# First full kernel: batch-normalised graph convolution, residual layer norm, adjacency-gated attention and second layer norm in fp32

A Trainium2 kernel in Tile, reviewed for correctness before it was run.

## The reference

~~~python
import numpy as np
import jax
import jax.numpy as jnp
def _softmax(x, axis=-1):
    return jax.nn.softmax(x, axis=axis)
def _gelu(x):
    return jax.nn.gelu(x, approximate=True)
def _silu(x):
    return jax.nn.silu(x)
def _sigmoid(x):
    return jax.nn.sigmoid(x)
def _layernorm(x, axis=-1, eps=1e-5):
    m = jnp.mean(x, axis=axis, keepdims=True)
    v = jnp.var(x, axis=axis, keepdims=True)
    return (x - m) / jnp.sqrt(v + eps)
def _scatter_add(tgt, idx, src, axis=0):
    return tgt.at[idx].add(src)
def _segment_sum(src, seg, n):
    return jax.ops.segment_sum(src, seg, n)
kernel_name = 'mk_adj_resnorm_d2_adj_256_a046ff'
def setup_inputs(seed: int = 0):
    np.random.seed(seed)
    _w = jnp.asarray
    def _rec_inputs():
        import jax
        import jax.numpy as jnp
        _gk = jax.random.key(seed)
        x = -0.0003929 + 0.9999 * jax.random.normal(jax.random.fold_in(_gk, 1), (16, 1024, 256), jnp.float32)
        _w = (1.0 + jnp.arange(1024, dtype=jnp.float32)) ** -0.5
        _w = _w / _w.mean()
        _pij = jnp.clip(0.03125 * _w[:, None] * _w[None, :], 0.0, 1.0)
        _a = jax.random.uniform(jax.random.fold_in(_gk, 2), (1024, 1024)) < _pij
        _a = jnp.logical_or(_a, jnp.swapaxes(_a, -1, -2))
        _a = jnp.logical_or(_a, jnp.eye(1024, dtype=bool))
        _af = _a.astype(jnp.float32)
        _af = _af * jax.random.uniform(jax.random.fold_in(_gk, 3), (1024, 1024), jnp.float32, 0.05, 1)
        adj = _af
        return x, adj
    x, adj = _rec_inputs()
    def _L0_gnn_setup():
        import jax, jax.numpy as jnp
        import numpy as np
        EPS = 1e-05
        def _batchnorm(x, gamma, beta):
            mu = jnp.mean(x, axis=0)
            var = jnp.var(x, axis=0)
            return (x - mu) * jax.lax.rsqrt(var + EPS) * gamma + beta
        key = jax.random.key(seed)
        ks = jax.random.split(key, 4)
        b, n, d, h, o = (32, 2048, 256, 512, 256)
        features = jax.random.normal(ks[0], (b, n, d), dtype=jnp.float32)
        A = jax.random.uniform(ks[1], (n, n), dtype=jnp.float32)
        lim1 = float(np.sqrt(6.0 / (d + h)))
        W1 = jax.random.uniform(ks[2], (h, d), minval=-lim1, maxval=lim1, dtype=jnp.float32)
        b1 = jnp.zeros((h,), jnp.float32)
        lim2 = float(np.sqrt(6.0 / (h + o)))
        W2 = jax.random.uniform(ks[3], (o, h), minval=-lim2, maxval=lim2, dtype=jnp.float32)
        b2 = jnp.zeros((o,), jnp.float32)
        g1 = jnp.ones((h,), jnp.float32)
        be1 = jnp.zeros((h,), jnp.float32)
        g2 = jnp.ones((o,), jnp.float32)
        be2 = jnp.zeros((o,), jnp.float32)
        return {'features': features, 'A': A, 'W1': W1, 'b1': b1, 'g1': g1, 'be1': be1, 'W2': W2, 'b2': b2, 'g2': g2, 'be2': be2}
    _L0_gnn_all = _L0_gnn_setup()
    _L0_gnn_in = {k: v for k, v in _L0_gnn_all.items() if k in ('W1', 'b1', 'g1', 'be1', 'W2', 'b2', 'g2', 'be2', )}
    del _L0_gnn_all
    def _L1_gnn_setup():
        import jax, jax.numpy as jnp
        import numpy as np
        HEADS = 4
        key = jax.random.key(seed)
        k1, k2, k3 = jax.random.split(key, 3)
        B, N, C = (16, 1024, 256)
        x = jax.random.normal(k1, (B, N, C), dtype=jnp.float32)
        para = jnp.ones((1, C, 32, 32), dtype=jnp.float32)
        adj = jax.random.normal(k2, (N, N), dtype=jnp.float32)
        kv_w = jax.random.normal(k3, (C, 2 * C), dtype=jnp.float32) * 0.02
        return {'x': x, 'para': para, 'adj': adj, 'kv_w': kv_w}
    _L1_gnn_all = _L1_gnn_setup()
    _L1_gnn_in = {k: v for k, v in _L1_gnn_all.items() if k in ('para', 'kv_w', )}
    del _L1_gnn_all
    return {
        "x": x,
        "adj": adj,
        "L0_gnn_W1": _L0_gnn_in["W1"],
        "L0_gnn_b1": _L0_gnn_in["b1"],
        "L0_gnn_g1": _L0_gnn_in["g1"],
        "L0_gnn_be1": _L0_gnn_in["be1"],
        "L0_gnn_W2": _L0_gnn_in["W2"],
        "L0_gnn_b2": _L0_gnn_in["b2"],
        "L0_gnn_g2": _L0_gnn_in["g2"],
        "L0_gnn_be2": _L0_gnn_in["be2"],
        "L1_gnn_para": _L1_gnn_in["para"],
        "L1_gnn_kv_w": _L1_gnn_in["kv_w"],
    }
def reference(x, adj, L0_gnn_W1, L0_gnn_b1, L0_gnn_g1, L0_gnn_be1, L0_gnn_W2, L0_gnn_b2, L0_gnn_g2, L0_gnn_be2, L1_gnn_para, L1_gnn_kv_w):
    import jax
    import jax.numpy as jnp
    def _L0_gnn_ref(features, A, W1, b1, g1, be1, W2, b2, g2, be2):
        import jax, jax.numpy as jnp
        import numpy as np
        EPS = 1e-05
        def _batchnorm(x, gamma, beta):
            mu = jnp.mean(x, axis=0)
            var = jnp.var(x, axis=0)
            return (x - mu) * jax.lax.rsqrt(var + EPS) * gamma + beta
        b, n, d = features.shape
        A_norm = A + jnp.eye(n, dtype=A.dtype)
        deg = jnp.sum(A_norm, axis=0) + jnp.sum(A_norm, axis=1) - jnp.diagonal(A_norm)
        dinv = jax.lax.rsqrt(deg)
        A_hat = A_norm * dinv[:, None] * dinv[None, :]
        agg = jnp.einsum('nm,bmd->bnd', A_hat, features)
        x = agg.reshape(-1, d)
        h = jax.nn.relu(_batchnorm(x @ W1.T + b1, g1, be1))
        out = h @ W2.T + b2
        out = _batchnorm(out, g2, be2)
        return out.reshape(b, n, -1)
    def _L1_gnn_ref(x, para, adj, kv_w):
        import jax, jax.numpy as jnp
        import numpy as np
        HEADS = 4
        B, N, C = x.shape
        h = HEADS
        hd = C // h
        fea = jnp.transpose(x, (0, 2, 1))
        c_adj = jnp.mean(fea, axis=1)
        diff = c_adj[:, None, :] - c_adj[:, :, None]
        A = jnp.abs(jnp.abs(jax.nn.sigmoid(diff) - 0.5) - 0.5) * 2.0
        A_s = (A + jnp.transpose(A, (0, 2, 1))) * 0.5
        Wg = adj[None, :, :] * A_s
        g = jnp.einsum('bcn,bnm->bcm', fea, Wg)
        g = jax.nn.relu(g * para.reshape(1, C, N))
        q = jnp.transpose(g, (0, 2, 1)).reshape(B, N, h, hd).transpose(0, 2, 1, 3)
        kv = (x @ kv_w).reshape(B, N, 2, h, hd).transpose(2, 0, 3, 1, 4)
        k, v = (kv[0], kv[1])
        scale = (1.0 + 1e-06) / (np.sqrt(hd) + 1e-06)
        attn = jax.nn.softmax(jnp.einsum('bhnd,bhmd->bhnm', q, k) * scale, axis=-1)
        out = jnp.einsum('bhnm,bhmd->bhnd', attn, v)
        return out.transpose(0, 2, 1, 3).reshape(B, N, C)
    x = _layernorm(x + _L0_gnn_ref(x, adj, L0_gnn_W1, L0_gnn_b1, L0_gnn_g1, L0_gnn_be1, L0_gnn_W2, L0_gnn_b2, L0_gnn_g2, L0_gnn_be2), axis=-1)
    x = _layernorm(x + _L1_gnn_ref(x, L1_gnn_para, adj, L1_gnn_kv_w), axis=-1)
    return x
~~~

## The kernel

A first version; none has passed the check yet.

The kernel computes both layers in one launch under a manual schedule. It builds the transposed normalised adjacency once, keeps all sixteen aggregated batches in SBUF, and runs the hidden matmul twice: once for batch statistics and once for the values. The second-layer input goes through DRAM. Attention then runs as a software pipeline over (batch, row block, head), with the next batch's layer norm and gated adjacency spread between the units as small pieces.

~~~python
from contextlib import ExitStack
import concourse.bass as bass
import concourse.tile as tile
from concourse import mybir
from concourse.bass import ts
from concourse.masks import make_identity
from concourse._compat import with_exitstack
F32 = mybir.dt.float32
AF = mybir.ActivationFunctionType
OP = mybir.AluOpType
AX = mybir.AxisListType
PSUM = bass.MemoryType.PSUM
DRAM = bass.MemoryType.DRAM
P = 128
EPS = 1e-5
HEADS = 4
@with_exitstack
def gnn_norm_attention_kernel(
    ctx: ExitStack,
    tc: tile.TileContext,
    x: bass.AP,
    adj: bass.AP,
    W1: bass.AP,
    b1: bass.AP,
    g1: bass.AP,
    be1: bass.AP,
    W2: bass.AP,
    b2: bass.AP,
    g2: bass.AP,
    be2: bass.AP,
    para: bass.AP,
    kv_w: bass.AP,
    out: bass.AP,
):
    nc = tc.nc
    B, N, C = x.shape
    H = W1.shape[0]
    NT = N // P
    CT = C // P
    HT = H // P
    FB = 512
    NH = N // FB
    HD = C // HEADS
    scale = (1.0 + 1e-6) / (HD**0.5 + 1e-6)
    const = ctx.enter_context(tc.tile_pool(name="const", bufs=1))
    dram = ctx.enter_context(tc.tile_pool(name="dram", bufs=1, space=DRAM))
    ctx.enter_context(tc.manual_schedule())
    ident = const.tile([P, P], F32, name="ident")
    make_identity(nc, ident)
    ones = const.tile([P, 1], F32, name="ones")
    nc.vector.memset(ones, 1.0)
    mhalf = const.tile([P, NT], F32, name="mhalf")
    nc.vector.memset(mhalf, -0.5)
    def rsqrt(dst, src, add):
        n = src.shape[1]
        if add:
            nc.gpsimd.tensor_scalar(dst, src, add, None, op0=OP.add)
            src = dst
        nc.gpsimd.tensor_tensor(dst, src, mhalf[:, :n], OP.pow)
    def load_vec(src, n, name):
        t = const.tile([P, n], F32, name=name)
        with nc.allow_non_contiguous_dma(reason="a few hundred numbers"):
            nc.sync.dma_start(t, src.rearrange("(c p) -> p c", p=P))
        return t
    yT_dram = [dram.tile([P, CT, N], F32, name=f"yT{b}") for b in range(B)]
    s2 = const.tile([P, CT], F32, name="s2")
    t2 = const.tile([P, CT], F32, name="t2")
    with ExitStack() as l0:
        w0 = l0.enter_context(tc.tile_pool(name="w0", bufs=1))
        aggp = l0.enter_context(tc.tile_pool(name="aggp", bufs=B))
        W1T = w0.tile([P, CT, H], F32, name="W1T")
        W2T = w0.tile([P, HT, C], F32, name="W2T")
        st1 = w0.tile([P, HT, B * NH, 6], F32, name="st1")
        st2 = w0.tile([P, CT, B * NH, 6], F32, name="st2")
        aggT = []
        def bn_affine(st, n, g, be, bias, s, t, add_bias, name):
            mv = w0.tile([P, n, 2], F32, name=f"mv_{name}")
            for c in range(n):
                nc.vector.bn_aggr(mv[:, c, :], st[:, c].rearrange("p k s -> p (k s)"))
            mu = w0.tile([P, n], F32, name=f"mu_{name}")
            if add_bias:
                nc.vector.tensor_add(mu, mv[:, :, 0], bias)
                nc.vector.tensor_sub(mu, bias, mu)
            else:
                nc.vector.tensor_scalar_mul(mu, mv[:, :, 0], -1.0)
            var = w0.tile([P, n], F32, name=f"var_{name}")
            nc.vector.tensor_copy(var, mv[:, :, 1])
            rs = w0.tile([P, n], F32, name=f"rs_{name}")
            rsqrt(rs, var, EPS)
            nc.vector.tensor_mul(s, rs, g)
            nc.vector.tensor_mul(mu, mu, s)
            nc.vector.tensor_add(t, mu, be)
        with ExitStack() as ph1:
            ahp = ph1.enter_context(tc.tile_pool(name="ahp", bufs=1))
            xp = ph1.enter_context(tc.tile_pool(name="xp", bufs=2))
            ps = ph1.enter_context(tc.tile_pool(name="ps1", bufs=4, space=PSUM))
            adj_r = adj.rearrange("(c p) m -> p c m", p=P)
            A = []
            for i in range(0, NT, 2):
                t = aggp.tile([P, CT, N], F32, tag="agg", name=f"A{i}")
                nc.sync.dma_start(t, adj_r[:, i : i + 2, :])
                A += [t[:, 0, :], t[:, 1, :]]
            xts = {}
            def load_x(b):
                if b < B:
                    xts[b] = xp.tile([P, NT, C], F32, tag="x", name=f"x{b}")
                    nc.sync.dma_start(xts[b], x[b].rearrange("(c p) d -> p c d", p=P))
            w1n = xp.tile([P, HT, C], F32, tag="w1n", bufs=1, name="w1n")
            nc.sync.dma_start(w1n, W1.rearrange("(c p) d -> p c d", p=P))
            w2n = xp.tile([P, CT, H], F32, tag="w2n", bufs=1, name="w2n")
            nc.sync.dma_start(w2n, W2.rearrange("(c p) d -> p c d", p=P))
            load_x(0)
            b1t, g1t, be1t = (load_vec(v, HT, n) for v, n in ((b1, "b1t"), (g1, "g1t"), (be1, "be1t")))
            b2t, g2t, be2t = (load_vec(v, CT, n) for v, n in ((b2, "b2t"), (g2, "g2t"), (be2, "be2t")))
            load_x(1)
            deg = w0.tile([P, NT], F32, name="deg")
            diag = w0.tile([P, NT], F32, name="diag")
            scr = w0.tile([P, P], F32, name="scr")
            for i in range(NT):
                blk = A[i][:, ts(i, P)]
                nc.vector.tensor_add(blk, blk, ident)
                nc.vector.tensor_reduce(deg[:, i : i + 1], A[i], AX.X, OP.add)
                nc.vector.scalar_tensor_tensor(
                    scr, blk, 1.0, ident, op0=OP.mult, op1=OP.mult, accum_out=diag[:, i : i + 1]
                )
            for c in range(HT):
                p = ps.tile([P, FB], F32, tag="a", name="pw1")
                for k in range(CT):
                    nc.tensor.transpose(p[:, ts(k, P)], w1n[:, c, ts(k, P)], ident)
                nc.scalar.copy(W1T[:, :, ts(c, P)], p[:, :C].rearrange("p (k f) -> p k f", k=CT))
            for c in range(CT):
                p = ps.tile([P, FB], F32, tag="a", name="pw2")
                for k in range(HT):
                    nc.tensor.transpose(p[:, ts(k, P)], w2n[:, c, ts(k, P)], ident)
                nc.scalar.copy(W2T[:, :, ts(c, P)], p.rearrange("p (k f) -> p k f", k=HT))
            pd = ps.tile([P, FB], F32, tag="a", name="pd")
            for j in range(NT):
                for i in range(NT):
                    nc.tensor.matmul(
                        pd[:, j : j + 1], A[i][:, ts(j, P)], ones, start=(i == 0), stop=(i == NT - 1)
                    )
            nc.vector.tensor_add(deg, deg, pd[:, :NT])
            nc.vector.tensor_sub(deg, deg, diag)
            dinv = w0.tile([P, NT], F32, name="dinv")
            rsqrt(dinv, deg, 0.0)
            AhT = ahp.tile([P, NT, N], F32, name="AhT")
            for i in range(NT):
                nc.vector.tensor_scalar_mul(A[i], A[i], dinv[:, i : i + 1])
            for j in range(NT):
                for h in range(NH):
                    p = ps.tile([P, FB], F32, tag="a", name="pat")
                    for k in range(FB // P):
                        i = h * (FB // P) + k
                        nc.tensor.transpose(p[:, ts(k, P)], A[i][:, ts(j, P)], ident)
                    if h % 2:
                        nc.vector.tensor_scalar_mul(AhT[:, j, ts(h, FB)], p, dinv[:, j : j + 1])
                    else:
                        nc.scalar.mul(AhT[:, j, ts(h, FB)], p, dinv[:, j : j + 1])
            def aggregate(b):
                aggT.append(aggp.tile([P, CT, N], F32, tag="agg", name=f"agg{b}"))
                for c in range(CT):
                    for h in range(NH):
                        p = ps.tile([P, FB], F32, tag="a", name="pa")
                        for k in range(NT):
                            nc.tensor.matmul(
                                p,
                                xts[b][:, k, ts(c, P)],
                                AhT[:, k, ts(h, FB)],
                                start=(k == 0),
                                stop=(k == NT - 1),
                            )
                        nc.scalar.copy(aggT[b][:, c, ts(h, FB)], p)
                load_x(b + 2)
            def hidden(pool, b, h, f):
                p = pool.tile([P, FB], F32, tag="h", name="ph")
                for k in range(CT):
                    nc.tensor.matmul(
                        p,
                        W1T[:, k, ts(f, P)],
                        aggT[b][:, k, ts(h, FB)],
                        start=(k == 0),
                        stop=(k == CT - 1),
                    )
                return p
            for b in range(B + 1):
                if b < B:
                    aggregate(b)
                if b > 0:
                    for h in range(NH):
                        for f in range(HT):
                            p = hidden(ps, b - 1, h, f)
                            nc.vector.bn_stats(st1[:, f, (b - 1) * NH + h, :], p)
        s1 = w0.tile([P, HT], F32, name="s1")
        t1 = w0.tile([P, HT], F32, name="t1")
        bn_affine(st1, HT, g1t, be1t, b1t, s1, t1, True, "bn1")
        with ExitStack() as ph2:
            hp = ph2.enter_context(tc.tile_pool(name="hp", bufs=2))
            yp = ph2.enter_context(tc.tile_pool(name="yp", bufs=3))
            ps = ph2.enter_context(tc.tile_pool(name="ps2", bufs=4, space=PSUM))
            units = [(b, h) for b in range(B) for h in range(NH)]
            hT = {}
            def first(u):
                b, h = units[u]
                hT[u] = hp.tile([P, HT, FB], F32, tag="hT", name=f"hT{u}")
                for f in range(HT):
                    p = hidden(ps, b, h, f)
                    nc.scalar.activation(
                        hT[u][:, f, :], p, AF.Relu, bias=t1[:, f : f + 1], scale=s1[:, f : f + 1]
                    )
            def second(u):
                b, h = units[u]
                y = yp.tile([P, CT, FB], F32, tag="y", name=f"y{u}")
                for c in range(CT):
                    p = ps.tile([P, FB], F32, tag="a", name="po")
                    for k in range(HT):
                        nc.tensor.matmul(
                            p, W2T[:, k, ts(c, P)], hT[u][:, k, :], start=(k == 0), stop=(k == HT - 1)
                        )
                    nc.vector.tensor_scalar(y[:, c, :], p, b2t[:, c : c + 1], None, op0=OP.add)
                    nc.vector.bn_stats(st2[:, c, b * NH + h, :], y[:, c, :])
                nc.sync.dma_start(yT_dram[b][:, :, ts(h, FB)], y)
            for u in range(len(units) + 1):
                if u < len(units):
                    first(u)
                if u > 0:
                    second(u - 1)
        bn_affine(st2, CT, g2t, be2t, None, s2, t2, False, "bn2")
    w = ctx.enter_context(tc.tile_pool(name="w", bufs=1))
    one = ctx.enter_context(tc.tile_pool(name="one", bufs=1))
    two = ctx.enter_context(tc.tile_pool(name="two", bufs=2))
    wgp = ctx.enter_context(tc.tile_pool(name="wgp", bufs=NT))
    sm = ctx.enter_context(tc.tile_pool(name="sm", bufs=4))
    ps_s = ctx.enter_context(tc.tile_pool(name="ps_s", bufs=2, space=PSUM))
    ps_t = ctx.enter_context(tc.tile_pool(name="ps_t", bufs=2, space=PSUM))
    ps_o = ctx.enter_context(tc.tile_pool(name="ps_o", bufs=2, space=PSUM))
    yts, xrs, x1s, x1Ts, css, crows, mvs = {}, {}, {}, {}, {}, {}, {}
    wgs, tmps = {}, {}
    kTs, qTs, vs = {}, {}, {}
    def load(b):
        yts[b] = one.tile([P, CT, N], F32, tag="yt", name=f"yt{b}")
        nc.sync.dma_start(yts[b], yT_dram[b])
        xrs[b] = one.tile([P, NT, C], F32, tag="xr", name=f"xr{b}")
        nc.sync.dma_start(xrs[b], x[b].rearrange("(c p) d -> p c d", p=P))
    load(0)
    adj_sb = w.tile([P, NT, N], F32, name="adj_sb")
    for i in range(0, NT, 2):
        nc.sync.dma_start(
            adj_sb[:, i : i + 2, :], adj[i * P : (i + 2) * P, :].rearrange("(c p) m -> p c m", p=P)
        )
    kvw = w.tile([P, CT, 2 * C], F32, name="kvw")
    nc.sync.dma_start(kvw, kv_w.rearrange("(c p) f -> p c f", p=P))
    para_sb = w.tile([P, CT, N], F32, name="para_sb")
    nc.sync.dma_start(para_sb, para.rearrange("o (c p) h w -> p c (o h w)", p=P))
    def ln_stats(r, name):
        st = sm.tile([P, 6], F32, tag="st", name=f"st_{name}")
        nc.vector.bn_stats(st, r)
        mv = sm.tile([P, 2], F32, tag="mv", name=f"mv_{name}")
        nc.vector.bn_aggr(mv, st)
        rs = sm.tile([P, 1], F32, tag="rs", name=f"rs_{name}")
        rsqrt(rs, mv[:, 1:2], EPS)
        return mv, rs
    def ln_apply(dst, r, mv, rs):
        nc.vector.tensor_scalar(dst, r, mv[:, 0:1], rs, op0=OP.subtract, op1=OP.mult)
    def bn2(b):
        for c in range(CT):
            nc.vector.tensor_scalar(
                yts[b][:, c, :], yts[b][:, c, :], s2[:, c : c + 1], t2[:, c : c + 1], op0=OP.mult, op1=OP.add
            )
        x1s[b] = two.tile([P, NT, C], F32, tag="x1", name=f"x1_{b}")
        x1Ts[b] = one.tile([P, CT, N], F32, tag="x1T", name=f"x1T_{b}")
        css[b] = two.tile([P, NT], F32, tag="cs", name=f"cs_{b}")
    def ln1_a(b, j):
        p = ps_t.tile([P, FB], F32, tag="t", name="py")
        for c in range(CT):
            nc.tensor.transpose(p[:, ts(c, P)], yts[b][:, c, ts(j, P)], ident)
        nc.vector.tensor_add(x1s[b][:, j, :], p[:, :C], xrs[b][:, j, :])
        mvs[b, j] = ln_stats(x1s[b][:, j, :], f"a{b}_{j}")
    def ln1_b(b, j):
        r = x1s[b][:, j, :]
        ln_apply(r, r, *mvs.pop((b, j)))
        nc.vector.tensor_reduce(css[b][:, j : j + 1], r, AX.X, OP.add)
    def x1_t(b, j):
        p = ps_t.tile([P, FB], F32, tag="t", name="px")
        for c in range(CT):
            nc.tensor.transpose(p[:, ts(c, P)], x1s[b][:, j, ts(c, P)], ident)
        nc.scalar.copy(x1Ts[b][:, :, ts(j, P)], p[:, :C].rearrange("p (c n) -> p c n", c=CT))
    def crow(b):
        nc.vector.tensor_scalar_mul(css[b], css[b], 1.0 / C)
        crows[b] = one.tile([P, N], F32, tag="crow", name=f"crow_{b}")
        for h in range(NH):
            p = ps_t.tile([P, FB], F32, tag="t", name="pc")
            for k in range(FB // P):
                j = h * (FB // P) + k
                nc.tensor.transpose(p[:, ts(k, P)], css[b][:, j : j + 1].to_broadcast([P, P]), ident)
            nc.scalar.copy(crows[b][:, ts(h, FB)], p)
    def wg_a(b, i):
        t = two.tile([P, N], F32, tag="tmp", name=f"tmp_{b}_{i}")
        tmps[b, i] = t
        nc.scalar.activation(t, crows[b], AF.Abs, bias=css[b][:, i : i + 1], scale=-1.0)
        nc.scalar.activation(t, t, AF.Tanh, scale=-0.5)
    def wg_b(b, i):
        wgs[b, i] = wgp.tile([P, N], F32, tag="wg", name=f"wg_{b}_{i}")
        nc.vector.scalar_tensor_tensor(
            wgs[b, i], tmps.pop((b, i)), 1.0, adj_sb[:, i, :], op0=OP.add, op1=OP.mult
        )
    def before(b):
        at = {}
        def put(u, f, *a):
            at.setdefault(u, []).append((f, a))
        put(2, bn2, b)
        for j in range(NT):
            put(j + 3, ln1_a, b, j)
            put(j + 4, ln1_b, b, j)
            put(j + 5, x1_t, b, j)
        put(NT + 5, crow, b)
        if b + 1 < B:
            put(NT + 5, load, b + 1)
        for i in range(NT):
            put(NT + 7 + 2 * i, wg_a, b, i)
            put(NT + 8 + 2 * i, wg_b, b, i)
        return at
    def qkv(b):
        kT = one.tile([P, CT, N], F32, tag="kT", name=f"kT_{b}")
        v = two.tile([P, NT, C], F32, tag="v", name=f"v_{b}")
        qT = one.tile([P, CT, N], F32, tag="qT", name=f"qT_{b}")
        kTs[b], vs[b], qTs[b] = kT, v, qT
        for c in range(CT):
            for h in range(NH):
                p = ps_t.tile([P, FB], F32, tag="t", name="pk")
                for k in range(CT):
                    nc.tensor.matmul(
                        p, kvw[:, k, ts(c, P)], x1Ts[b][:, k, ts(h, FB)], start=(k == 0), stop=(k == CT - 1)
                    )
                nc.scalar.copy(kT[:, c, ts(h, FB)], p)
        for j in range(0, NT, 2):
            p = ps_t.tile([P, FB], F32, tag="t", name="pv")
            for a in range(2):
                for k in range(CT):
                    nc.tensor.matmul(
                        p[:, ts(a, C)],
                        x1Ts[b][:, k, ts(j + a, P)],
                        kvw[:, k, C:],
                        start=(k == 0),
                        stop=(k == CT - 1),
                    )
            nc.scalar.copy(v[:, j : j + 2, :], p.rearrange("p (a c) -> p a c", a=2))
        for c in range(CT):
            for h in range(NH):
                p = ps_t.tile([P, FB], F32, tag="t", name="pg")
                for k in range(NT):
                    nc.tensor.matmul(
                        p,
                        x1s[b][:, k, ts(c, P)],
                        wgs[b, k][:, ts(h, FB)],
                        start=(k == 0),
                        stop=(k == NT - 1),
                    )
                qs = qT[:, c, ts(h, FB)]
                nc.vector.tensor_mul(qs, p, para_sb[:, c, ts(h, FB)])
                nc.vector.tensor_scalar(qs, qs, 0.0, scale, op0=OP.max, op1=OP.mult)
    units = [(b, i, h) for b in range(B) for i in range(NT) for h in range(HEADS)]
    S, E, ET, NM, DEN, O, R = {}, {}, {}, {}, {}, {}, {}
    def scores(u):
        b, i, h = units[u]
        p0 = (h % 2) * HD
        S[u] = ps_s.tile([P, N], F32, tag="s", name=f"s{u}")
        for m in range(NH):
            nc.tensor.matmul(
                S[u][:, ts(m, FB)],
                qTs[b][p0 : p0 + HD, h // 2, ts(i, P)],
                kTs[b][p0 : p0 + HD, h // 2, ts(m, FB)],
                start=True,
                stop=True,
            )
        NM[u] = sm.tile([P, 1], F32, tag="nm", name=f"nm{u}")
        nc.vector.reduce_max(NM[u], S[u], AX.X, negate=True)
    def exps(u):
        b, i, h = units[u]
        if h == 0:
            DEN[b, i] = sm.tile([P, HEADS], F32, tag="den", name=f"den{u}")
        E[u] = two.tile([P, N], F32, tag="e", name=f"e{u}")
        nc.scalar.activation(
            E[u], S.pop(u), AF.Exp, bias=NM.pop(u), scale=1.0, accum_out=DEN[b, i][:, h : h + 1]
        )
    def transpose_e(u):
        ET[u] = two.tile([P, N], F32, tag="et", name=f"et{u}")
        for m in range(NH):
            p = ps_t.tile([P, FB], F32, tag="t", name="pe")
            for k in range(FB // P):
                nc.tensor.transpose(p[:, ts(k, P)], E[u][:, ts(m * (FB // P) + k, P)], ident)
            if m % 2:
                nc.vector.tensor_copy(ET[u][:, ts(m, FB)], p)
            else:
                nc.scalar.copy(ET[u][:, ts(m, FB)], p)
        E.pop(u)
    def attend(u):
        b, i, h = units[u]
        if h == 0:
            O[b, i] = ps_o.tile([P, C], F32, tag="o", name=f"o{u}")
        for k in range(NT):
            nc.tensor.matmul(
                O[b, i][:, ts(h, HD)],
                ET[u][:, ts(k, P)],
                vs[b][:, k, ts(h, HD)],
                start=(k == 0),
                stop=(k == NT - 1),
            )
        ET.pop(u)
    def finish_a(b, i):
        rd = sm.tile([P, HEADS], F32, tag="rd", name=f"rd_{b}_{i}")
        nc.vector.reciprocal(rd, DEN.pop((b, i)))
        r = sm.tile([P, C], F32, tag="r", name=f"r_{b}_{i}")
        for h in range(HEADS):
            nc.vector.scalar_tensor_tensor(
                r[:, ts(h, HD)],
                O[b, i][:, ts(h, HD)],
                rd[:, h : h + 1],
                x1s[b][:, i, ts(h, HD)],
                op0=OP.mult,
                op1=OP.add,
            )
        O.pop((b, i))
        R[b, i] = (r, ln_stats(r, f"z{b}_{i}"))
    def finish_b(b, i):
        r, mr = R.pop((b, i))
        ln_apply(r, r, *mr)
        nc.sync.dma_start(out[b, ts(i, P), :], r)
    first_pieces = before(0)
    for u in sorted(first_pieces):
        for f, a in first_pieces[u]:
            f(*a)
    nu = NT * HEADS
    pieces = {}
    done = None
    for u in range(len(units) + 3):
        if u < len(units):
            b, i, h = units[u]
            if u % nu == 0:
                qkv(b)
                pieces = before(b + 1) if b + 1 < B else {}
            scores(u)
        if 0 <= u - 1 < len(units):
            transpose_e(u - 1)
        if u < len(units):
            exps(u)
        if done is not None:
            finish_b(*done)
            done = None
        if 0 <= u - 2 < len(units):
            attend(u - 2)
            b, i, h = units[u - 2]
            if h == HEADS - 1:
                finish_a(b, i)
                done = (b, i)
        for f, a in pieces.pop(u % nu, []):
            f(*a)
_INS = [
    "x",
    "adj",
    "L0_gnn_W1",
    "L0_gnn_b1",
    "L0_gnn_g1",
    "L0_gnn_be1",
    "L0_gnn_W2",
    "L0_gnn_b2",
    "L0_gnn_g2",
    "L0_gnn_be2",
    "L1_gnn_para",
    "L1_gnn_kv_w",
]
_OUTS = [((16, 1024, 256), "float32")]
def kernel(**inputs):
    import numpy as _np
    import concourse.bacc as _bacc
    import concourse.tile as _tile
    from concourse import mybir as _mybir
    from concourse.bass_utils import run_bass_kernel_spmd as _run
    nc = _bacc.Bacc("TRN2", target_bir_lowering=False, num_devices=1)
    arrays, args = {}, []
    for name in _INS:
        a = _np.ascontiguousarray(inputs[name])
        arrays[f"in_{name}_dram"] = a
        args.append(
            nc.dram_tensor(f"in_{name}_dram", a.shape, _mybir.dt.from_np(a.dtype), kind="ExternalInput").ap()
        )
    for i, (shape, dtype) in enumerate(_OUTS):
        dt = _mybir.dt.from_np(_np.dtype(dtype))
        args.append(nc.dram_tensor(f"out_{i}_dram", shape, dt, kind="ExternalOutput").ap())
    with _tile.TileContext(nc) as tc:
        gnn_norm_attention_kernel(tc, *args)
    r = _run(nc, [arrays], core_ids=[0])
    got = tuple(r.results[0][f"out_{i}_dram"] for i in range(len(_OUTS)))
    return got[0]
~~~

## The check

The check is the build for the chip, then a run in the instruction-level simulator with its race detector on. The run must end, and the outputs must be finite and agree with the reference within bounds. The ways it can end:

A. it passes
B. a data race: two accesses to the same memory (SBUF, PSUM or DRAM) that nothing orders, a PSUM bank conflict among them
C. a semaphore race: a wait that different increments can meet, or an increment or clear that is not ordered with a wait and can change what the wait sees
D. deadlock or hang: instructions wait on each other for ever, whether the build finds the cycle, the simulator stops, or the run times out
E. NaN or inf turns up in an output or on the way
F. wrong values: finite, but they differ from the reference by more than the check allows
G. a read of memory that was never written or still holds another tile's data, or an access out of bounds
H. the build refuses the kernel: no space, an operand or instruction that the hardware rules do not allow, or a check of the builder such as low-precision accumulation
I. the chip stops the program with an error

## The review, before the run

**SBUF space.**
- The first phase is tightest. `aggp` takes 16 x 8 KiB = 128 KiB, `AhT` 32, `xp` 16 + 4 + 4, `w0` about 13.5 and `const` about 1. That is roughly 198 KiB against about 208 KiB usable (the Trainium skill, "SBUF — State Buffer").
- The attention phase sums to about 182 KiB: `w` 44, `one` 44, `two` 56, `wgp` 32, `sm` about 5.

**PSUM space.** `ps1` and `ps2` each hold two one-bank tags x 4 = 8 banks. Later `ps_s` takes 2 x 2, `ps_t` 2 and `ps_o` 2, which is again exactly 8.

**Slots against program order.** With code order kept, a deadlock needs a first write that precedes the last use of the tile it displaces.
- `agg`: 4 adjacency tiles plus 16 results share 16 slots. Results 12 to 15 reuse adjacency slots whose last readers, the `pat` transposes, come earlier.
- `yt`, `xr` (one slot): `load(b + 1)` sits at step 13, and `ln1_a` last reads them at step 10.
- `x1` (two slots): batch b is first written at step 3 of batch b-1. `finish_a(b-2, 7)` falls at step 1, so the margin is two steps.
- `x1T` and `wg`: first written at steps 5 and 16; the previous batch's readers are in `qkv` at step 0.
- `kT`, `qT` (one slot): written in `qkv(b)`, after the last `scores` of b-1.
- `v` (two slots): the trailing `attend` calls of b-1 overlap only batch b.
- `e`, `et`: `transpose_e(u-1)` precedes `exps(u)`. ET[u-3] was consumed in the previous trip.
- `mv`, `rs`, `r`, `den`: at most two or three are live, against four slots.
- The last piece is at step 30, below `nu` = 32, so none is dropped. The loop's three extra trips drain `transpose_e`, `attend` and `finish_b`.

**PSUM groups.** The column groups in `pd`, `pv` and `O` share a bank but run one after another. A later `start` clears bits, not data (the Trainium skill, "PSUM — Partial Sum Buffer"), so finished columns survive. `S` spans two banks with one matmul in each. `exps` needs `NM`, so ScalarE reads a score bank only after VectorE has finished. Every vector instruction has at most one PSUM tensor input.

**DRAM.** `yT_dram` tiles are pool tiles, so the batch-norm round trip is tracked.

**Algebra.**
- `deg` is row sum plus column sum minus diagonal, with the identity already added.
- `AhT[:, j, n]` is A_hat[n, m], which is what `aggT` contracts.
- `mu` reduces to -mean on the pre-bias product, matching `scale=s1`, `bias=t1`.
- The gate is 1 - tanh(|d|/2), computed as `Tanh` at scale -0.5, then plus one, then times the unmodified `adj` reloaded from DRAM.
- Scaling after the ReLU is safe: the reference too applies `scale` after its ReLU.
- Heads sit at partitions 0 and 64 in both matmul operands.
- `crow` transposes a broadcast column, so every partition receives the row of means.

**Uninitialised reads.** All 32 entries of `st1` and `st2` are written. So are all four `DEN` columns before `reciprocal`, and all eight `css` columns before `crow`.

**Numerics.** Everything is fp32. The softmax subtracts the row maximum. `deg` is above 1, and `pow` sees only positive values. The GpSimd operands of `rsqrt` are all in SBUF.

**Remaining doubts.** These are operand and builder rules.
- `nc.gpsimd.tensor_tensor(dst, src, mhalf[:, :n], OP.pow)` depends on that operation being accepted on GpSimd.
- `para.rearrange("o (c p) h w -> p c (o h w)")` merges a size-one outer dimension with inner ones. Its stride does not chain, so it needs a builder that ignores unit dimensions.
- `accum_out=diag[:, i : i + 1]` must be a sum. A product would give a zero diagonal and wrong degrees.
- Tiles without a tag must take the tag from `name`. Otherwise the six `load_vec` tiles would fight over one slot.

Each has a natural reading under which the code is right. The `rsqrt` helper deserves the least trust, because every normalisation passes through it.

Chances: A 0.66, B 0.03, C 0.01, D 0.06, E 0.02, F 0.07, G 0.02, H 0.12, I 0.01.

Forecast: A

## The result

The version passed the check.

## Why

No earlier try and no run with a part left out is shown. The pass shows that the whole holds. The reasons below are read from the code, and every slip named is not run.

**The attention pipeline.** In trip u the code calls `scores(u)`, `transpose_e(u - 1)`, `exps(u)` and `attend(u - 2)`, in that order. `transpose_e(u - 1)` writes ET[u-1] while ET[u-2] is still waiting for `attend(u - 2)` later in the same trip. ET[u-3] was last read one trip earlier. Two `et` slots are therefore just enough. With one slot, the write of ET[u-1] would need a release that only the later `attend` gives, a wait against code order.

**The tail.** `for u in range(len(units) + 3)` runs u to 514, since there are 16 x 8 x 4 = 512 units. The last `attend` falls at u = 513 and sets `done`; `finish_b` follows at u = 514. With `+ 2`, the last 128 rows of `out` would never be stored.

**Residual tile reuse.** `x1` has two slots. Batch b is first written by `ln1_a` at step 3 of batch b-1. The last reader of batch b-2 is `finish_a` at step 1. Had `ln1_a` started at step 0, its write would have come ahead of the reader it must wait for.

**Pieces and batch start.** The last piece is `wg_b` at step 8 + 8 + 14 = 30, below `nu` = 32. `qkv(b + 1)` therefore finds all eight `wgs` written. Pieces spaced three steps apart would pass 31 and be dropped when `pieces` is replaced.

**Shared PSUM banks.** `pd`, `pv` and `O` each hold several column groups. In each, the k or i loop is innermost, so one group ends before the next `start` clears the bank's written bits. The finished data stays. With the contraction loop outside the column loop, a later `start` would make an open group's next matmul overwrite its partial sum.

**Adjacency storage.** `A` lives in four `agg` slots and is overwritten in place by the identity and `dinv`. All its readers, ending with the `pat` transposes, precede `aggregate(0)`. Attention reloads the raw values into `adj_sb`, so the gate does not see the normalised matrix.

**Batch-norm algebra.** For the first norm, `nc.vector.tensor_sub(mu, bias, mu)` after the add gives minus the mean of the pre-bias product. That is what `bias=t1` with `scale=s1` needs on the raw matmul output. The second norm takes its statistics from `y`, which already holds `b2t`, and passes `add_bias` False. Both forms give minus the mean of whatever the statistics recorded, so the branch itself adds no bias term. Statistics taken before `b2t` is added, with `y` still holding it, would leave an extra bias term, though with the all-zero `b2` of this reference the values would not move.

**The DRAM round trip.** `yT_dram[b]` is a pool tile, stored in two halves by `second` and read whole by `load`. Tile can thus order the DMA read behind both writes.

**What the pass settles.** The builder accepts `OP.pow` on GpSimd and the `para` rearrange. The untagged tiles do not share one slot: the six vectors of `load_vec` would otherwise block one another.

**What it does not settle.** The error bounds are not printed, so the numerical margin is unknown. That `accum_out=diag[:, i : i + 1]` is a sum fits the pass, but nothing tests it alone. The zero biases leave the bias algebra unexercised.

## On a chip

No run on a chip is shown. The softmax and the gate go through `AF.Exp` and `AF.Tanh`, and the Trainium skill, "ScalarE: Activation LUTs", says the engine evaluates tabulated cubics, with `exp` measured up to 165 ULP off, so the margin there is open. Nothing shown says how GpSimd's `OP.pow` rounds on silicon.

## The review in hindsight

The forecast was right. The deciding step was to place first writes against last reads in trip numbers: `x1` at step 3 against step 1, the last piece at step 30 against `nu` = 32, and `ET[u-3]` consumed one trip before its slot is needed. That settled by counts the slot order of the tags the review lists and that no piece is dropped; `tmp`, `crow`, `cs`, `x`, `y` and `hT`, among others, it does not list.

The four remaining doubts were about what the builder accepts and what `accum_out` computes. No line of the kernel could close them. The pass closed the operand rules and the tagging question. It only supports the sum reading of `accum_out`.

Two further gaps stand out. The review counts slots inside each pool but never examines the phase boundary, where `w0` and `aggp` close and `w`, `one` and `two` open over the freed space while earlier matmuls may still be reading. The race detector reported nothing there. The review also accepts the algebra without noting that `b1`, `b2`, `be1` and `be2` are all zero and the gains and `para` all one in this check, so a misplaced or permuted one of those terms would not have shown.

## What to carry to other kernels

In a software pipeline under a fixed order, write down the trip of each tile's first write and of the last read of the tile whose slot it takes. In straight code, if every such read, and every write of the tile whose slot is taken, comes first in code order, the slots cannot bring a deadlock; here two `et` slots and a two-step margin on `x1` were enough. Where several accumulation groups share one PSUM bank, check that the contraction loop is innermost. Check also which inputs are zeros or ones, because a pass says little about the terms they hide.
